# A change to a kernel

A Trainium2 kernel in raw Bass. Each change is traced through the code before it is run; then its result is given, and at the end why.

## The inputs

From the reference program:

~~~python
kernel_name = 'mk_perceiver_d2_seqx_r4_f7acd6'
~~~

The reference program's inputs, by name, type and shape:

~~~text
x: float32 [2, 256, 256]
ctx_1024: float32 [2, 4096, 256]
L0_xattn_Wq: float32 [256, 256]
L0_xattn_bq: float32 [256]
L0_xattn_Wk: float32 [256, 256]
L0_xattn_bk: float32 [256]
L0_attn_Wq: float32 [256, 256]
L0_attn_bq: float32 [256]
L0_attn_Wk: float32 [256, 256]
L0_attn_bk: float32 [256]
L0_attn_Wv: float32 [256, 256]
L0_attn_bv: float32 [256]
L0_attn_Wo: float32 [256, 256]
L0_attn_bo: float32 [256]
L0_attn_beta: float32 [1]
L0_ffn_cn_w1: float32 [256, 256]
L0_ffn_cn_b1: float32 [256]
L0_ffn_cn_w2: float32 [256, 128]
L0_ffn_cn_b2: float32 [128]
L0_ffn_cn_w3: float32 [128, 64]
L0_ffn_cn_b3: float32 [64]
L0_ffn_cn_w4: float32 [64, 1]
L0_ffn_cn_b4: float32 [1]
L0_ffn_gc_w1: float32 [256, 128]
L0_ffn_gc_b1: float32 [128]
L0_ffn_gc_w2: float32 [128, 64]
L0_ffn_gc_b2: float32 [64]
L0_ffn_gc_w3: float32 [64, 1]
L0_ffn_gc_b3: float32 [1]
L0_ffn_adaptive_range: float32 [1]
L1_xattn_Wq: float32 [256, 256]
L1_xattn_bq: float32 [256]
L1_xattn_Wk: float32 [256, 256]
L1_xattn_bk: float32 [256]
L1_xattn_Wv: float32 [256, 256]
L1_xattn_bv: float32 [256]
L1_attn_Q: float32 [16, 64, 256]
L1_attn_K: float32 [16, 64, 256]
L1_attn_VO: float32 [16, 256, 256]
L1_ffn_in_proj_w: float32 [768, 256]
L1_ffn_in_proj_b: float32 [768]
L1_ffn_out_proj_w: float32 [256, 256]
L1_ffn_out_proj_b: float32 [256]
L1_ffn_ln1_g: float32 [256]
L1_ffn_ln1_b: float32 [256]
L1_ffn_ln2_g: float32 [256]
L1_ffn_ln2_b: float32 [256]
L1_ffn_wg: float32 [256, 8]
L1_ffn_w1: float32 [8, 256, 1024]
L1_ffn_b1: float32 [8, 1024]
L1_ffn_w2: float32 [8, 1024, 256]
L1_ffn_b2: float32 [8, 256]
~~~

## The kernel

This version passes the check below. Parts that the changes do not touch are left out, as marked.

~~~python
from contextlib import ExitStack
from itertools import chain
import math
import numpy as np
import concourse.bass as bass
from concourse import mybir
ALU = mybir.AluOpType
ACT = mybir.ActivationFunctionType
AX = mybir.AxisListType
F32 = mybir.dt.float32
F16 = mybir.dt.float16
U32 = mybir.dt.uint32
P = 128
B, SEQ, D = 2, 256, 256
N = B * SEQ
NT = N // P
DC = D // P
KV = 4096
CH = 512
NCH = KV // CH
KT = CH // P
NG = B * NCH
NU = NT
NJ = NU * NCH
SRING = 11
AHEAD = 3
TURN = 2
PRING = 3
EPS = 1e-5
SHIFT = 10 * math.log(2.0)
VO_SCALE = 64.0
SCALES = (1.0 / 32, 1.0 / 16)
# ... lines 33 to 36 left out
FC = FF // P
CYCLES = 3
COLS = ["x_bq0", "x_bq1", "x_bk0", "x_bk1", "y_bq0", "y_bq1", "y_bk0", "y_bk1", "cn_b1_0", "cn_b1_1", "cn_b2",
        "cn_b3", "cn_b4", "gc_b1", "gc_b2", "gc_b3", "beta", "ar", "sgn0", "sgn1", "neghalf"]
COL = {n: i for i, n in enumerate(COLS)}
NORMS = [("x", 0), ("x", 1), ("a", 0), ("f", 0), ("y", 0), ("a", 1), ("f", 1), ("y", 1), ("l", 0), ("l", 1), ("m", 0),
         ("m", 1)]
NORM = {n: i for i, n in enumerate(NORMS)}
POOL_CUTS = NCH
LA_WAIT = 4
def steps_of(order):
    return [(kind, u, c) for kind, u, c0, c1 in order for c in range(c0, c1)]
ORDER = steps_of([step for u in range(0, NU, 2) for step in (
    ("S", u, 0, 8), ("S", u + 1, 0, 3), ("A", u, 0, 4), ("S", u + 1, 3, 8), ("A", u, 4, 8), ("A", u + 1, 0, 8))])
PREP_AT = [0, 1, 2, 3, 4, 5, 6, 8, 11, 14, 16, 23, 25, 27, 29]
SIDE_AT = (
# ... lines 53 to 57 left out
def acc_bank(u):
    return 6 if u % 2 == 0 else 1
def side_banks(what, b=0):
    return (4, 5, 7) if what == "x" else (2, 3, 7) if (what, b) != ("l", 1) else (4, 5, 7)
def side_steps(L, half, steps):
    for _ in range(SIDE_AT[L].count(half)):
        next(steps, None)
def ahead(order, i, n):
    j = i + n
    return order[j][1:] if 0 <= j < len(order) and order[j][0] == "A" else None
def finishes(order, i, n):
    j = i - n
    return order[j][1] if 0 <= j < len(order) and order[j][0] == "A" and order[j][2] == NCH - 1 else None
def build(nc, x, ctx, consts, cols, w_x, w_a, w_ao, b_a, w_f1, w_f2, w_f3, w_f4, w_g1, w_g2, w_g3, w_y, w_yv, b_yv,
          w_l, w_vo, w_in, w_out, rows6, w_gate, w_e1, b_e1, w_e2, b_e2, consts6, out):
    with ExitStack() as stack:
        def sb(name, shape, dt=F32):
            return stack.enter_context(nc.sbuf_tensor(name, shape, dt))
        sems = {}
        def s(name):
            if name not in sems:
                sems[name] = stack.enter_context(nc.semaphore(name))
            return sems[name]
        ps = stack.enter_context(nc.psum_tensor("ps", [P, 8, 512], F32))
        def bank(i, **dims):
            return ps[:, i, :] if not dims else ps[:, i, :].rearrange("p (a b) -> p a b", **dims)
        ctx_nat = sb("ctx_nat", [P, B * KV // P * D])
        ctx_tr = sb("ctx_tr", [P, DC * B * KV])
        arena = sb("arena", [P, 8192])
        work = sb("work", [P, 4096])
        wts = sb("wts", [P, 4224])
        X = sb("X", [P, NT, D])
        pth = sb("pth", [P, 2, CH], F16)
        ptl = sb("ptl", [P, 2, CH], F16)
        qtl = sb("qtl", [P, 2, DC, N], F16)
        const = sb("const", [P, 3, P])
        ident, tri, tris = const[:, 0, :], const[:, 1, :], const[:, 2, :]
# ... lines 95 to 106 left out
        CN = ctx_nat[:, :].bitcast(F16).rearrange("p (t h d) -> p t h d", h=2, d=D)
        CT = ctx_tr[:, :].bitcast(F16).rearrange("p (c h k) -> p c h k", c=DC, h=2)
        S = arena[:, 0:SRING * CH].rearrange("p (n k) -> p n k", n=SRING)
        pt3 = arena[:, SRING * CH:(SRING + 1) * CH].bitcast(F16).rearrange("p (h k) -> p h k", h=2)
        PH, PL = [pth[:, 0], pth[:, 1], pt3[:, 0]], [ptl[:, 0], ptl[:, 1], pt3[:, 1]]
        stage = work[:, 0:2048].rearrange("p (r t d) -> p r t d", r=2, d=D)
        xn = work[:, 2048:2560].rearrange("p (t d) -> p t d", d=D)
        xnT = work[:, 2560:3072].rearrange("p (c n) -> p c n", c=DC)
        qT = work[:, 3072:3584].rearrange("p (c n) -> p c n", c=DC)
        ident16 = work[:, 3584:3648].bitcast(F16)
        on = work[:, 3584:3840]
        onT = work[:, 3840:4096].rearrange("p (c n) -> p c n", c=DC)
        wa = arena[:, 6144:7680].rearrange("p (c n) -> p c n", c=DC)
        wao = arena[:, 7680:8192].rearrange("p (c n) -> p c n", c=DC)
        F2 = work[:, 0:2048].rearrange("p (t f) -> p t f", t=2)
        qk2 = [work[:, 3072:3584], work[:, 2048:2560]]
        v2 = work[:, 3584:4096].rearrange("p (t d) -> p t d", t=2)
        t2 = work[:, 2560:3072]
        s2 = sb("s2", [P, P])
        h1, h2, h3 = work[:, 0:512].rearrange("p (c n) -> p c n", c=2), work[:, 512:768], work[0:64, 768:1024]
        th, cpl, tw = work[:, 1024:1280], work[:, 1280:1536], work[:, 1536:2048].rearrange("p (c n) -> p c n", c=2)
        def cut(a, shape, **dims):
            n = int(np.prod(shape))
            ap = wts[0:P, a:a + n]
            return ap if len(shape) == 1 else ap.rearrange("p (c n) -> p c n", c=shape[0])
        wx = wts[:, 0:1024].rearrange("p (w c n) -> p w c n", w=2, c=DC)
        ba = wts[:, 1024:2048]
        wyv = cut(2048, (DC, D))
        byv = wts[:, 2560:2816]
        wf1 = cut(2816, (DC, D))
        wf2 = cut(3328, (DC, P))
        wf3 = wts[:, 3584:3648]
        wf4 = wts[0:64, 3648:3776]
        wg1 = cut(3776, (DC, P))
        wg2 = wts[:, 4032:4096]
        wg3 = wts[0:64, 4096:4224]
        wl_stage = ctx_nat[:, 0:4096].rearrange("p (j n) -> p j n", j=H5 // 2)
        wl = ctx_nat[:, 4096:8192].bitcast(F16).rearrange("p (j h n) -> p j h n", j=H5 // 2, h=2)
        QK5 = ctx_tr[:, 0:8192].bitcast(F16).rearrange("p (h j i n) -> p h j i n", h=2, j=H5 // 2, i=2)
        xl5 = [a.bitcast(F16).rearrange("p (h t d) -> p h t d", h=2, t=2) for a in (wts[:, 0:512], ctx_tr[:, 12800:13312])]
        xT5 = work[:, 2560:3584].bitcast(F16).rearrange("p (h c n) -> p h c n", h=2, c=DC)
        P5 = ctx_tr[:, 14336:15360].rearrange("p (r t u) -> p r t u", r=2, t=2)
        oT5 = ctx_tr[:, 15360:16384].bitcast(F16).rearrange("p (r h c n) -> p r h c n", r=2, h=2, c=DC)
        vo = arena[:, :].bitcast(F16).rearrange("p (n h c d) -> p n h c d", n=H5, h=2, c=DC)
        vo_stage = work[:, 0:2048].rearrange("p (h c n) -> p h c n", h=4, c=DC)
        nb5, l5 = small[:, 40:44].rearrange("p (r t) -> p r t", r=2), small[:, 44:48].rearrange("p (r t) -> p r t", r=2)
        tail, rest = ctx_tr[:, 12288:16384], arena[:, 4096:8192]
        w1 = ctx_nat[:, :].rearrange("p (e c f) -> p e c f", e=E6, c=DC)
        w2 = [ctx_tr[:, 2048 * e:2048 * e + 2048] if e < 6 else arena[:, 2048 * (e - 6):2048 * (e - 5)] for e in range(E6)]
        w2 = [w.rearrange("p (f n) -> p f n", f=FC) for w in w2]
        w6i = work[:, 0:1536].rearrange("p (c n) -> p c n", c=DC)
        w6o = work[:, 1536:2048].rearrange("p (c n) -> p c n", c=DC)
        r6 = wts[:, 0:2048]
        b6i, b6o, ln1g, ln1b, ln2g, ln2b = (r6[:, a:z] for a, z in ((0, 768), (768, 1024), (1024, 1280), (1280, 1536),
                                                                    (1536, 1792), (1792, 2048)))
        b2r = wts[:, 2816:3840].rearrange("p (g n) -> p g n", g=E6 // 2)
        wgt = wts[:, 3840:3856].rearrange("p (c n) -> p c n", c=DC)
        b1c = wts[:, 3856:3920].rearrange("p (e f) -> p e f", e=E6)
        x0 = tail[:, 0:1024].rearrange("p (t d) -> p t d", t=NT)
        x0T = tail[:, 1024:2048].rearrange("p (c n) -> p c n", c=DC)
        o6 = tail[:, 2048:3072].rearrange("p (t d) -> p t d", t=NT)
        oT6 = tail[:, 3072:4096].rearrange("p (c n) -> p c n", c=DC)
        qkv = ctx_nat[:, 12288:15360].rearrange("p (t n) -> p t n", t=NT)
        prods = [rest[:, 3072:4096], rest[:, 2048:3072]]
        Sm = rest[:, 0:1024].bitcast(F16).rearrange("p (t n) -> p t n", t=NT)
        ST = rest[:, 1024:2048].bitcast(F16).rearrange("p (g n) -> p g n", g=E6 // 2)
        y1 = tail[:, 3072:4096].bitcast(F16).rearrange("p (h t d) -> p h t d", h=2, t=NT)
        disT = tail[:, 2048:3072].rearrange("p (c n) -> p c n", c=DC)
        yy = tail[:, 3072:4096].bitcast(F16).rearrange("p (g h n) -> p g h n", g=E6 // 2, h=2)
        hh = [tail[:, 1024:2048], work[:, 3072:4096]]
        hT = [rest[:, 2048 + 1024 * i:3072 + 1024 * i].rearrange("p (f n) -> p f n", f=FC) for i in range(2)]
        ys = rest[:, 0:256]
        iota, rev, e64 = work[:, 3072:3584], work[:, 3584:3592], work[:, 3592:3600]
        by_batch = lambda a, j: a.rearrange("p c (b t n) -> p c b t n", b=B, t=2)[:, :, :, j, :]
        id16 = s2[:, 0:64].bitcast(F16)
        m_ = work[:, 2560:3072]
        bst4 = m_[:, 0:24].rearrange("p (t k) -> p t k", t=NT)
        mv4 = m_[:, 24:32].rearrange("p (t k) -> p t k", t=NT)
# ... lines 185 to 187 left out
        lg, e8, t8, u8 = (m_[:, 128 + 32 * i:160 + 32 * i].rearrange("p (t e) -> p t e", t=NT) for i in range(4))
        oh = m_[:, 256:272].bitcast(F16).rearrange("p (t e) -> p t e", t=NT)
        ones16, tris16 = (m_[:, 288 + 64 * i:352 + 64 * i].bitcast(F16) for i in range(2))
        x_tiles = x.rearrange("(t p) d -> p t d", p=P)
        ctx_tiles = ctx.rearrange("(g t p) d -> g p t d", p=P, t=KT)
        out_tiles = out.rearrange("(t p) d -> p t d", p=P)
        def queries_times_keys(engine, j):
            q = qkv[:, j:NT:2, 0:256].unsqueeze(2).broadcast_to([P, 2, 2, D])
            k = qkv[:, j:NT:2, 256:512].unsqueeze(1).broadcast_to([P, 2, 2, D])
            return engine.tensor_tensor(prods[j].rearrange("p (l m d) -> p l m d", l=2, m=2), q, k, ALU.mult)
        block = stack.enter_context(nc.Block())
        @block.sync
        def _(sp):
# ... lines 201 to 227 left out
            load_w1 = lambda e: sp.dma_start(w1[:, e], w_e1[e].rearrange("(c p) f -> p c f", p=P)).then_inc(s("w1_in%d" % e), 16)
            load_w2 = lambda e: sp.dma_start(w2[e], w_e2[e].rearrange("(f p) d -> p f d", p=P)).then_inc(s("w2_in%d" % e), 16)
            def load_vo(q):
                if q >= 2:
                    sp.wait_ge(s("vo_hi"), 2 * q - 2)
                    sp.wait_ge(s("vo_lo"), 2 * q - 2)
                sp.dma_start(vo_stage[:, 2 * (q % 2):2 * (q % 2) + 2], w_vo[2 * q:2 * q + 2].rearrange("h (c p) n -> p h c n", p=P))\
                    .then_inc(s("vo_in%d" % (q % 2)), 16)
# ... lines 236 to 249 left out
            sp.wait_ge(s("l_proj"), H5)
            sp.dma_start(work[:, 3072:3600], consts6).then_inc(s("w6_in"), 16)
            for e in range(4):
                load_w1(e)
# ... lines 254 to 269 left out
        def _(pe):
            def turn_norm(what, b):
                k = NORM[what, b]
                pe.wait_ge(s("xn"), k + 1)
                if k == 0:
                    pe.wait_ge(s("const_in"), 32)
                for c in range(DC):
                    for t in range(2):
                        mm = pe.transpose(ps[:, side_banks(what, b)[0], (c * 2 + t) * P:(c * 2 + t + 1) * P],
                                          xn[:, t, c * P:(c + 1) * P], ident)
                mm.then_inc(s("xn_turned"), 1)
# ... lines 281 to 352 left out
            def feed_forward(b):
# ... lines 354 to 359 left out
                for i in range(CYCLES):
# ... lines 361 to 378 left out
                    if i == 0:
                        pe.wait_ge(s("f_gs"), 3 * b + 1)
                        pe.matmul(ps[0:64, 7, 1:2], wg2, g1s, start=True, stop=True).then_inc(s("f_g"), 1)
                    yield
                    pe.wait_ge(s("f_h2"), n + 1)
                    pe.matmul(ps[0:64, 3, SEQ:2 * SEQ], wf3, h2, start=True, stop=True).then_inc(s("f_3"), 1)
                    if i == 0:
                        pe.wait_ge(s("f_gs"), 3 * b + 2)
                        pe.wait_ge(s("wrep"), 2)
                        pe.matmul(ps[:, 7, 2:3], wg3, g2s[0:64, :], start=True, stop=True).then_inc(s("f_g"), 1)
                    yield
                    pe.wait_ge(s("f_h3"), n + 1)
                    if i == 0:
                        pe.wait_ge(s("f_gs"), 3 * b + 3)
                    pe.matmul(ps[:, 7, SEQ:2 * SEQ], wf4, h3, start=True, stop=True).then_inc(s("f_4"), 1)
                    yield
                    yield
# ... lines 396 to 401 left out
            def side(b):
                yield from linear_attention(b)
                yield from feed_forward(b)
                yield from project("y", b)
# ... lines 406 to 438 left out
            def turn(L, u, c):
                j = L * NJ + u * NCH + c
                pe.wait_ge(s("exp"), j + 1)
                if j >= 2:
                    pe.wait_ge(s("pt_hi"), j - 1)
                    pe.wait_ge(s("pt_lo"), j - 1)
                else:
                    pe.wait_ge(s("qt_lo"), B)
                for i in range(KT):
                    mm = pe.transpose(ps[:, 4 + j % 2, i * P:(i + 1) * P], S[:, (j) % SRING, i * P:(i + 1) * P], ident)
                mm.then_inc(s("pt"), 1)
# ... lines 450 to 466 left out
            def finish_turn(u):
                pe.wait_ge(s("y_on"), u + 1)
                if u:
                    pe.wait_ge(s("acc_free"), NU + u)
                for c in range(DC):
                    mm = pe.transpose(ps[:, 6, c * P:(c + 1) * P], on[:, c * P:(c + 1) * P], ident)
                mm.then_inc(s("y_onT_ps"), 1)
            def finish_v(u):
                pe.wait_ge(s("y_onT"), u + 1)
                pe.wait_ge(s("wyv_in"), 32)
                for c in range(DC):
                    mm = pe.matmul(ps[:, 6, D:2 * D], onT[:, c, :], wyv[:, c, :], start=(c == 0), stop=(c == DC - 1))
                mm.then_inc(s("y_v"), 1)
# ... lines 480 to 500 left out
            def enter_low_rank():
                yield
                yield
                turn_norm("l", 0)
                for _ in range(1 + H5 // 2):
                    yield
# ... lines 507 to 536 left out
                def turn5(i):
                    pe.wait_ge(s("l_norm"), i + 1)
                    if i >= 2:
                        pe.wait_ge(s("l_pt_lo"), i - 1)
                    for u in range(2):
                        for t in range(2):
                            mm = pe.transpose(ps[:, 2 + i % 2, (2 * u + t) * P:(2 * u + t + 1) * P],
                                              P5[:, i % 2, t, u * P:(u + 1) * P], ident)
                    mm.then_inc(s("l_pt"), 1)
# ... lines 546 to 559 left out
                def out5(i):
                    h, b = i % H5, i // H5
                    pe.wait_ge(s("l_ot_lo"), i + 1)
                    pe.wait_ge(s("vo_lo"), h + 1)
                    for t in range(2):
                        for c in range(DC):
                            for n, (oh, vh) in enumerate(((0, 0), (0, 1), (1, 0))):
                                mm = pe.matmul(ps[:, 6 + b, t * D:(t + 1) * D], oT5[:, i % 2, oh, c, t * P:(t + 1) * P],
                                               vo[:, h, vh, c, :], start=(h == 0 and t == 0 and c == 0 and n == 0),
                                               stop=(h == H5 - 1 and c == DC - 1 and n == 2), skip_group_check=True)
                    mm.then_inc(s("l_vo"), 1)
# ... lines 571 to 584 left out
            def turn_pair(src, j, n0, name):
                for c in range(DC):
                    for b in range(B):
                        mm = pe.transpose(ps[:, n0 + j, (c * 2 + b) * P:(c * 2 + b + 1) * P],
                                          src[:, 2 * b + j, c * P:(c + 1) * P], ident)
                mm.then_inc(s(name), 1)
            def turn_latents(b, to):
                pe.wait_ge(s("xn"), NORM["m", b] + 1)
                for c in range(DC):
                    for t in range(2):
                        mm = pe.transpose(ps[:, to, (c * 2 + t) * P:(c * 2 + t + 1) * P], x0[:, 2 * b + t, c * P:(c + 1) * P], ident)
                mm.then_inc(s("xn_turned"), 1)
# ... lines 597 to 633 left out
            def experts():
# ... lines 635 to 645 left out
                pe.wait_ge(s("id16"), 1)
                pe.matmul(ps[:, 7, 0:NT * E6], tris16, oh.rearrange("p t e -> p (t e)"), start=True, stop=False, skip_group_check=True)
                for k in range(1, NT):
                    mm = pe.matmul(ps[:, 7, k * E6:NT * E6], ones16, oh[:, 0:NT - k, :].rearrange("p t e -> p (t e)"),
                                   start=False, stop=(k == NT - 1), skip_group_check=True)
                mm.then_inc(s("m_cum"), 1)
                pe.wait_ge(s("m_y1_lo"), 2)
                pe.wait_ge(s("id16"), 1)
                for t in range(NT):
                    pe.wait_ge(s("m_S"), t + 1)
                    for c in range(DC):
                        for h in range(2):
                            mm = pe.matmul(ps[:, c, :], y1[:, h, t, c * P:(c + 1) * P], Sm[:, t, :], start=(t == 0 and h == 0),
                                           stop=(t == NT - 1 and h == 1))
                        if t == NT - 1:
                            mm.then_inc(s("m_dis_ps"), 1)
                for g in range(E6 // 2):
                    to = ps[:, 2 + g, 0:SEQ].bitcast(F16)
                    for t in range(NT):
                        mm = pe.transpose(to[:, t * P:(t + 1) * P], Sm[:, t, g * P:(g + 1) * P], id16)
                    mm.then_inc(s("m_ST_ps"), 1)
                def hidden(g):
                    if g == 0:
                        pe.wait_ge(s("m_dis"), 2)
                    else:
                        pe.wait_ge(s("m_h"), 2 * g)
                    for e in (2 * g, 2 * g + 1):
                        pe.wait_ge(s("w1_in%d" % e), 16)
                        o = 64 * (e % 2)
                        for f in range(2):
                            for c in range(DC):
                                mm = pe.matmul(ps[o:o + 64, f, :], disT[:, c, e * CAP:(e + 1) * CAP],
                                               w1[:, e, c, f * 512:(f + 1) * 512], start=(c == 0), stop=(c == DC - 1))
                    mm.then_inc(s("m_h_ps"), 1)
                def turn_hidden(g):
                    pe.wait_ge(s("m_h"), 2 * g + 2)
                    if g == 0:
                        pe.wait_ge(s("m_ST"), 4)
                    else:
                        pe.wait_ge(s("m_hT"), 2 * g)
                    for f in range(FC):
                        mm = pe.transpose(ps[:, 2 + f // 4, (f % 4) * P:(f % 4 + 1) * P], hh[g % 2][:, f * P:(f + 1) * P], ident)
                    mm.then_inc(s("m_hT_ps"), 1)
                def down(g):
                    if g:
                        pe.wait_ge(s("m_y"), g)
                    for half, e in ((0, 2 * g), (0, 2 * g + 1), (1, 2 * g), (1, 2 * g + 1)):
                        pe.wait_ge(s("m_hT"), 2 * g + 1 + half)
                        pe.wait_ge(s("w2_in%d" % e), 16)
                        o = 64 * (e % 2)
                        for f in range(half * FC // 2, (half + 1) * FC // 2):
                            mm = pe.matmul(ps[o:o + 64, 4, 0:D], hT[g % 2][:, f, o:o + 64], w2[e][:, f, :],
                                           start=(f == 0), stop=(f == FC - 1), skip_group_check=True)
                    mm.then_inc(s("m_y_ps"), 1)
                def combine(g):
                    pe.wait_ge(s("m_y"), g + 1)
                    for b in range(B):
                        for t in (2 * b, 2 * b + 1):
                            for h in range(2):
                                mm = pe.matmul(ps[:, 6 + b, (t % 2) * D:(t % 2 + 1) * D], ST[:, g, t * P:(t + 1) * P], yy[:, g, h],
                                               start=(g == 0 and t % 2 == 0 and h == 0), stop=(g == E6 // 2 - 1 and h == 1),
                                               skip_group_check=True)
                        if g == E6 // 2 - 1:
                            mm.then_inc(s("m_comb"), 1)
                G = E6 // 2
                hidden(0)
                for g in range(G):
                    turn_hidden(g)
                    if g + 1 < G:
                        hidden(g + 1)
                    down(g)
                    if g:
                        combine(g - 1)
                combine(G - 1)
            first = project("x", 0)
            for _ in range(4):
                next(first)
# ... lines 723 to 731 left out
        def _(act):
            def project(what, b):
                k = (what == "y") * B + b
                yield
                yield
                yield
                yield
                act.wait_ge(s("px_qt"), k + 1)
                if k >= 2:
                    act.wait_ge(s("score"), (b + 1) * 2 * NCH)
                act.activation(qtl[:, 0, :, b * SEQ:(b + 1) * SEQ], bank(7, a=DC), ACT.Copy).then_inc(s("qt_hi"), 1)
                yield
            def linear_attention(b):
# ... lines 745 to 801 left out
            def side(b):
                yield from linear_attention(b)
                yield from feed_forward(b)
                yield from project("y", b)
            def cut_hi(g):
                act.wait_ge(s("ctx_in%d" % (g % 2)), 16 * (g // 2 + 1))
                act.activation(CN[:, g * KT:(g + 1) * KT, 0, :], stage[:, g % 2], ACT.Copy).then_inc(s("ctx_hi"), 1)
            def prep_out(g):
                act.wait_ge(s("ctT_ps"), g + 1)
                act.activation(CT[:, :, 0, g * CH:(g + 1) * CH],
                               ps[:, 2, :].bitcast(F16).rearrange("p (c k) -> p c k", c=DC), ACT.Copy).then_inc(s("ctT_hi"), 1)
            def exp(L, u, c):
                j = L * NJ + u * NCH + c
                if c == 0:
                    act.wait_ge(s("ebias"), L * NU + u + 1)
                    act.wait_ge(s("score_copied"), L * NJ + (u + 1) * NCH)
                act.activation(S[:, j % SRING, :], S[:, j % SRING, :], ACT.Exp, bias=ebias[:, u:u + 1],
                               scale=SCALES[L], accum_out=ls[:, u, c:c + 1]).then_inc(s("exp"), 1)
            def pt_hi(L, u, c):
                j = L * NJ + u * NCH + c
                act.wait_ge(s("pt"), j + 1)
                if j >= PRING:
                    act.wait_ge(s("av"), j - PRING + 1)
                act.activation(PH[j % PRING], ps[:, 4 + j % 2, :], ACT.Copy).then_inc(s("pt_hi"), 1)
            def score_copy(L, u, c):
                n = L * NJ + u * NCH + c
                act.wait_ge(s("score"), n + 1)
                if n >= SRING:
                    act.wait_ge(s("pt"), n - SRING + 1)
                act.activation(S[:, n % SRING, :], ps[:, n % 2, :], ACT.Copy).then_inc(s("score_copied"), 1)
# ... lines 832 to 849 left out
            def x_hi(b):
                act.wait_ge(s("xn"), NORM["l", b] + 1)
                act.activation(xl5[b][:, 0], xn, ACT.Copy).then_inc(s("l_x_hi"), 1)
            def xT_hi(b):
                act.wait_ge(s("xn_turned"), NORM["l", b] + 1)
                act.activation(xT5[:, 0, :, b * SEQ:(b + 1) * SEQ], bank(side_banks("l", b)[0], a=DC), ACT.Copy).then_inc(s("l_xT_hi"), 1)
            def enter_low_rank():
                yield
                yield
                x_hi(0)
                xT_hi(0)
                yield
                for j in range(H5 // 2):
                    act.wait_ge(s("wl_in%d" % (j // 2)), 16)
                    act.activation(wl[:, j, 0], wl_stage[:, j], ACT.Copy).then_inc(s("wl_hi"), 1)
                    yield
            def low_rank_attention():
                def vo_hi(h):
                    act.wait_ge(s("vo_in%d" % (h // 2 % 2)), 16 * (h // 4 + 1))
                    act.activation(vo_stage[:, h % 4], vo_stage[:, h % 4], ACT.Copy, scale=VO_SCALE).then_inc(s("vo_scaled"), 1)
                    act.wait_ge(s("vo_scaled"), h + 1)
                    act.activation(vo[:, h, 0], vo_stage[:, h % 4], ACT.Copy).then_inc(s("vo_hi"), 1)
                act.wait_ge(s("av"), 2 * NJ)
                for b in range(B):
                    cols = slice(b * SEQ, (b + 1) * SEQ)
                    for j in range(H5 // 2):
                        n = b * (H5 // 2) + j
                        act.wait_ge(s("l_proj"), n + 1)
                        act.activation(QK5[:, 0, j, :, cols], bank(n % 4, a=2), ACT.Copy).then_inc(s("l_hi"), 1)
                        if n == 2:
                            x_hi(1)
                            xT_hi(1)
                        if n in (7, 9, 11):
                            vo_hi((n - 7) // 2)
                def exp5(i):
                    act.wait_ge(s("l_max"), i + 1)
                    if i >= 2:
                        act.wait_ge(s("l_pt"), i - 1)
                    for t in range(2):
                        act.activation(P5[:, i % 2, t, :], ps[:, i % 2, t * SEQ:(t + 1) * SEQ], ACT.Exp, bias=nb5[:, i % 2, t:t + 1],
                                       scale=1.0 / 16, accum_out=l5[:, i % 2, t:t + 1]).then_inc(s("l_exp"), 1)
                def hi5(i):
                    act.wait_ge(s("l_pt"), i + 1)
                    if i >= 2:
                        act.wait_ge(s("l_pv"), i - 1)
                    act.activation(pth[:, i % 2, :], ps[:, 2 + i % 2, :], ACT.Copy).then_inc(s("l_pt_hi"), 1)
                def oT(i):
                    act.wait_ge(s("l_pv"), i + 1)
                    if i >= 2:
                        act.wait_ge(s("l_vo"), i - 1)
                    act.activation(oT5[:, i % 2, 0], bank(4 + i % 2, a=DC), ACT.Copy).then_inc(s("l_ot_hi"), 1)
                for i in range(2 * H5 + 4):
                    if i < 2 * H5:
                        exp5(i)
                    if 0 <= i - 2 < 2 * H5:
                        hi5(i - 2)
                    if 0 <= i - 3 < 2 * H5:
                        oT(i - 3)
                    if i + 3 < H5:
                        vo_hi(i + 3)
            def last_part():
                def y_hi(g):
                    act.wait_ge(s("m_ys"), g + 1)
                    act.activation(yy[:, g, 0], ys, ACT.Copy).then_inc(s("m_y_hi"), 1)
# ... lines 914 to 929 left out
                for g in (0, 2):
                    act.wait_ge(s("m_ST_ps"), g + 1)
                    act.activation(ST[:, g, :], ps[:, 2 + g, 0:SEQ].bitcast(F16), ACT.Copy).then_inc(s("m_ST"), 1)
                for g in range(E6 // 2):
                    act.wait_ge(s("m_h_ps"), g + 1)
# ... lines 935 to 940 left out
            C = lambda name, n=P: col[0:n, COL[name]:COL[name] + 1]
# ... lines 942 to 955 left out
        def _(pool):
            def layernorm(what, b):
                pool.wait_ge(s("var"), NORM[what, b] + 1)
                nh = col[:, COL["neghalf"]:COL["neghalf"] + 1].broadcast_to([P, 2])
                pool.tensor_tensor(rstd[:, :], mv[:, :, 1], nh, ALU.pow).then_inc(s("rstd"), 1)
            def linear_attention(b):
                layernorm("a", b)
                for t in range(2):
                    n = 2 * b + t
                    pool.wait_ge(s("a_soft"), n + 1)
                    f4 = F2[:, t, :].rearrange("p (h a d) -> p h a d", a=D2, d=D2)
                    k4 = qk2[t][:, D:2 * D].rearrange("p (h a) -> p h a", a=D2).unsqueeze(3).broadcast_to([P, H2, D2, D2])
                    v4 = v2[:, t, :].rearrange("p (h d) -> p h d", d=D2).unsqueeze(2).broadcast_to([P, H2, D2, D2])
                    pool.tensor_tensor(f4, k4, v4, ALU.mult).then_inc(s("a_F"), 1)
# ... lines 970 to 997 left out
            for k, pair in enumerate((slice(0, NT, 2), slice(1, NT, 2), slice(0, 2), slice(2, 4))):
                pool.wait_ge(s("m_var"), k + 1)
                pool.tensor_tensor(rstd4[:, pair], mv4[:, pair, 1], nh, ALU.pow).then_inc(s("m_rstd"), 1)
        @block.vector
        def _(dve):
            steps = [0]
            def link(ins):
                steps[0] += 1
                ins.then_inc(s("dve_chain"), 1)
                dve.wait_ge(s("dve_chain"), steps[0])
            told = {}
            def publish(ins, name):
                told[name] = told.get(name, 0) + 1
                ins.then_inc(s(name), 1)
                dve.wait_ge(s(name), told[name])
            C = lambda name, n=P: col[0:n, COL[name]:COL[name] + 1]
            def layernorm(what, b, to=None):
                k = NORM[what, b]
                to = xn if to is None else to
# ... lines 1017 to 1023 left out
                link(last)
                dve.tensor_scalar(mv[:, :, 1], mv[:, :, 1], EPS, None, ALU.add).then_inc(s("var"), 1)
                yield
                dve.wait_ge(s("rstd"), k + 1)
# ... lines 1028 to 1033 left out
            def turned(what, b):
                k = NORM[what, b]
                dve.wait_ge(s("xn_turned"), k + 1)
                dve.tensor_copy(xnT, bank(side_banks(what)[0], a=DC)).then_inc(s("xnT"), 1)
            def project(what, b):
                k = (what == "y") * B + b
# ... lines 1040 to 1112 left out
            def feed_forward(b):
# ... lines 1114 to 1120 left out
                dve.wait_ge(s("xnT"), NORM["f", b] + 1)
                dve.tensor_reduce(gsum, xnT, AX.X, ALU.add).then_inc(s("f_sum"), 1)
                yield
                for i in range(CYCLES):
# ... lines 1125 to 1141 left out
            def side(b):
                yield from linear_attention(b)
                yield from feed_forward(b)
                yield from project("y", b)
            def cut_lo(g):
                if g >= POOL_CUTS:
                    return
                dve.wait_ge(s("ctx_in%d" % (g % 2)), 16 * (g // 2 + 1))
                dve.wait_ge(s("ctx_hi"), g + 1)
                dve.tensor_tensor(CN[:, g * KT:(g + 1) * KT, 1, :], stage[:, g % 2], CN[:, g * KT:(g + 1) * KT, 0, :],
                                  ALU.subtract).then_inc(s("ctx_lo"), 1)
            def prep_out(g):
                dve.wait_ge(s("ctT_ps"), g + 1)
                dve.tensor_copy(CT[:, :, 1, g * CH:(g + 1) * CH].bitcast(U32),
                                ps[:, 3, :].bitcast(U32).rearrange("p (c k) -> p c k", c=DC)).then_inc(s("ctT_lo"), 1)
            def score_max(L, u, c):
                n = L * NJ + u * NCH + c
                dve.wait_ge(s("score_copied"), n + 1)
                dve.tensor_reduce(mx[:, u, c:c + 1], S[:, n % SRING, :], AX.X, ALU.max).then_inc(s("score_max"), 1)
                if c < NCH - 1:
                    return
                dve.wait_ge(s("score_max"), n + 1)
                link(dve.tensor_reduce(mrow[:, u:u + 1], mx[:, u, :], AX.X, ALU.max))
                link(dve.tensor_scalar(negb[:, u:u + 1], mrow[:, u:u + 1], rq[:, u:u + 1], -SCALES[L], ALU.add, ALU.mult))
                if L:
                    dve.wait_ge(s("exp"), (u + 1) * NCH)
                dve.tensor_tensor(ebias[:, u:u + 1], negb[:, u:u + 1], rqs[:, u:u + 1], ALU.add).then_inc(s("ebias"), 1)
            def pt_lo(L, u, c):
                j = L * NJ + u * NCH + c
                dve.wait_ge(s("pt_hi"), j + 1)
                dve.tensor_tensor(PL[j % PRING], ps[:, 4 + j % 2, :], PH[j % PRING], ALU.subtract).then_inc(s("pt_lo"), 1)
            def finish(L, u):
                dve.wait_ge(s("exp"), L * NJ + (u + 1) * NCH)
                link(dve.tensor_reduce(lsum[:, u:u + 1], ls[:, u, :], AX.X, ALU.add))
                link(dve.reciprocal(rl[:, u:u + 1], lsum[:, u:u + 1]))
                dve.wait_ge(s("av"), L * NJ + (u + 1) * NCH)
# ... lines 1178 to 1181 left out
                else:
                    if u:
                        dve.wait_ge(s("y_onT_ps"), u)
                    link(dve.tensor_scalar(on, ps[:, acc_bank(u), 0:D], rl[:, u:u + 1], None, ALU.mult))
                    dve.scalar_tensor_tensor(on, ps[:, acc_bank(u), D:2 * D], rl[:, u:u + 1], on, ALU.mult, ALU.add).then_inc(s("y_on"), 1)
            def finish_turn(u):
                dve.wait_ge(s("y_onT_ps"), u + 1)
                dve.tensor_copy(onT, ps[:, 6, 0:D].rearrange("p (c n) -> p c n", c=DC)).then_inc(s("y_onT"), 1)
            def finish_v(u):
                dve.wait_ge(s("y_v"), u + 1)
                dve.wait_ge(s("wyv_in"), 32)
                xs = X[:, u, :]
                link(dve.tensor_tensor(xs, xs, ps[:, 6, D:2 * D], ALU.add))
                publish(dve.tensor_tensor(xs, xs, byv, ALU.add), "acc_free")
            def attend(L, side_of):
                order = ORDER
                for i, (kind, u, c) in enumerate(order):
# ... lines 1199 to 1208 left out
                    elif c == NCH - 1:
                        finish(L, u)
                    if L == 1 and finishes(order, i, 1) is not None:
                        finish_turn(finishes(order, i, 1))
                    if L == 1 and finishes(order, i, 2) is not None:
                        finish_v(finishes(order, i, 2))
                    if L == 1 and i + 1 == len(order):
# ... lines 1216 to 1220 left out
            def x_lo(b):
                dve.wait_ge(s("l_x_hi"), b + 1)
                dve.tensor_tensor(xl5[b][:, 1], xn, xl5[b][:, 0], ALU.subtract).then_inc(s("l_x_lo"), 1)
            def x_turned(b):
                dve.wait_ge(s("l_xT_hi"), b + 1)
                cols = slice(b * SEQ, (b + 1) * SEQ)
                dve.tensor_tensor(xT5[:, 1, :, cols], bank(side_banks("l", b)[0], a=DC), xT5[:, 0, :, cols], ALU.subtract)\
                    .then_inc(s("xnT"), 1)
            def enter_low_rank():
                yield from layernorm("l", 0)
                yield
                x_turned(0)
                yield
                x_lo(0)
                for _ in range(H5 // 2):
                    yield
            def low_rank_attention():
                dve.wait_ge(s("l_x_lo"), 1)
                for _ in layernorm("l", 1):
                    pass
                for b in range(B):
                    cols = slice(b * SEQ, (b + 1) * SEQ)
                    for j in range(H5 // 2):
                        n = b * (H5 // 2) + j
                        dve.wait_ge(s("l_hi"), n + 1)
                        dve.tensor_tensor(QK5[:, 1, j, :, cols], bank(n % 4, a=2), QK5[:, 0, j, :, cols], ALU.subtract)\
                            .then_inc(s("l_lo"), 1)
                        if n == 2:
                            x_lo(1)
                            x_turned(1)
                def max5(i):
                    dve.wait_ge(s("l_score%d" % (i % 2)), i // 2 + 1)
                    link(dve.tensor_reduce(nb5[:, i % 2, :], bank(i % 2, a=2), AX.X, ALU.max))
                    dve.tensor_scalar(nb5[:, i % 2, :], nb5[:, i % 2, :], -1.0 / 16, None, ALU.mult).then_inc(s("l_max"), 1)
                def lo5(i):
                    dve.wait_ge(s("l_pt_hi"), i + 1)
                    dve.tensor_tensor(ptl[:, i % 2, :], ps[:, 2 + i % 2, :], pth[:, i % 2, :], ALU.subtract)\
                        .then_inc(s("l_pt_lo"), 1)
                def norm5(i):
                    dve.wait_ge(s("l_exp"), 2 * i + 2)
                    link(dve.reciprocal(l5[:, i % 2, :], l5[:, i % 2, :]))
                    for t in range(2):
                        o = dve.tensor_scalar(P5[:, i % 2, t, :], P5[:, i % 2, t, :], l5[:, i % 2, t:t + 1], 1024.0, ALU.mult, ALU.mult)
                    o.then_inc(s("l_norm"), 1)
                def leave(b):
                    dve.wait_ge(s("l_vo"), (b + 1) * H5)
                    xs = X[:, 2 * b:2 * b + 2, :]
                    publish(dve.scalar_tensor_tensor(xs, bank(6 + b, a=2), 1.0 / (1024 * VO_SCALE), xs, ALU.mult, ALU.add), "x5")
                def enter_last():
                    leave(0)
                    yield
                    yield from layernorm("m", 0, x0[:, 0:2, :])
                    yield
                    dve.wait_ge(s("xn_turned"), NORM["m", 0] + 1)
                    dve.tensor_copy(x0T[:, :, 0:SEQ], bank(6, a=DC)).then_inc(s("m_xT"), 1)
                    yield
                    dve.wait_ge(s("w6_in"), 16 * 14)
                    for n in range(4):
# ... lines 1279 to 1283 left out
                def oT_lo(i):
                    dve.wait_ge(s("l_ot_hi"), i + 1)
                    dve.tensor_tensor(oT5[:, i % 2, 1], bank(4 + i % 2, a=DC), oT5[:, i % 2, 0], ALU.subtract)\
                        .then_inc(s("l_ot_lo"), 1)
                for i in range(2 * H5 + 3):
# ... lines 1289 to 1296 left out
                    if i >= H5 + 4:
                        next(early, None)
                leave(1)
            def norm_stats(a, k, tiles):
                for t in tiles:
                    o = dve.bn_stats(bst4[:, t, :], a[:, t, :])
                link(o)
                for t in tiles:
                    o = dve.bn_aggr(mv4[:, t, :], bst4[:, t, :])
                link(o)
                pair = slice(tiles[0], tiles[1] + 1, tiles[1] - tiles[0])
                dve.tensor_scalar(mv4[:, pair, 1], mv4[:, pair, 1], EPS, None, ALU.add).then_inc(s("m_var"), 1)
            def norm_apply(a, k, tiles, g, to, beta):
                for t in tiles:
                    o = dve.scalar_tensor_tensor(a[:, t, :], a[:, t, :], mv4[:, t, 0:1], g, ALU.subtract, ALU.mult)
                link(o)
                dve.wait_ge(s("m_rstd"), k + 1)
                for t in tiles:
                    o = dve.scalar_tensor_tensor(to[:, t, :], a[:, t, :], rstd4[:, t:t + 1], beta(t), ALU.mult, ALU.add)
                return o
            def last_attention():
# ... lines 1318 to 1323 left out
                dve.wait_ge(s("xn_turned"), NORM["m", 1] + 1)
                dve.tensor_copy(x0T[:, :, SEQ:2 * SEQ], bank(3, a=DC)).then_inc(s("m_xT"), 1)
                dve.wait_ge(s("m_qkv0"), 4)
                def qkv_out(j):
                    dve.wait_ge(s("m_qkv_ps"), j + 1)
                    publish(dve.tensor_tensor(qkv[:, 2 + j, :], ps[:, 4 * j:4 * j + 2, :].rearrange("p b n -> p (b n)")[:, 0:768],
                                              b6i, ALU.add), "m_qkv")
                def scores6(j):
                    link(dve.tensor_reduce(sc[:, j].rearrange("p l m h -> p (l m h)"), prods[j].rearrange("p (g d) -> p g d", d=HD6),
                                           AX.X, ALU.add))
                    both = smx[:, j].unsqueeze(2).broadcast_to([P, 2, 2, H6])
                    link(dve.tensor_tensor(smx[:, j], sc[:, j, :, 0, :], sc[:, j, :, 1, :], ALU.max))
                    publish(dve.tensor_tensor(sc[:, j], sc[:, j], both, ALU.subtract), "m_sub")
# ... lines 1337 to 1369 left out
            def experts():
# ... lines 1371 to 1391 left out
                for t in range(NT):
                    dve.tensor_scalar(Sm[:, t, :], iota, slot[:, t:t + 1], None, ALU.is_equal).then_inc(s("m_S"), 1)
                dve.wait_ge(s("m_exp8"), 1)
                link(dve.tensor_reduce(gate, e8, AX.X, ALU.add))
# ... lines 1396 to 1403 left out
                G = E6 // 2
                def h_out(g):
                    dve.wait_ge(s("m_h_ps"), g + 1)
                    dve.wait_ge(s("m_h"), 2 * g + 1)
                    if g >= 2:
                        dve.wait_ge(s("m_hT_ps"), g - 1)
                    dve.tensor_copy(hh[g % 2][:, 512:1024], ps[:, 1, :]).then_inc(s("m_h"), 1)
                def hT_out(g):
                    dve.wait_ge(s("m_hT_ps"), g + 1)
                    for f in range(2):
                        bias = b1c[:, 2 * g:2 * g + 2, 4 * f:4 * f + 4].rearrange("p e f -> p f e").unsqueeze(3)\
                            .broadcast_to([P, 4, 2, 64])
                        dve.tensor_tensor(hT[g % 2][:, 4 * f:4 * f + 4, :].rearrange("p f (e n) -> p f e n", e=2),
                                          ps[:, 2 + f, :].rearrange("p (f e n) -> p f e n", f=4, e=2), bias, ALU.add)\
                            .then_inc(s("m_hT"), 1)
                def y_out(g):
                    dve.wait_ge(s("m_y_ps"), g + 1)
                    publish(dve.tensor_tensor(ys, ps[:, 4, 0:D], b2r[:, g, :], ALU.add), "m_ys")
                    dve.wait_ge(s("m_y_hi"), g + 1)
                    dve.tensor_tensor(yy[:, g, 1], ys, yy[:, g, 0], ALU.subtract).then_inc(s("m_y"), 1)
# ... lines 1424 to 1445 left out
            dve.tensor_scalar(cB, C("ar"), 0.3, None, ALU.mult)
            dve.tensor_scalar(b3h, C("gc_b3"), 0.5, None, ALU.mult).then_inc(s("halves"), 1)
            first = project("x", 0)
            for _ in range(3):
# ... lines 1450 to 1461 left out
def chunked(w):
    return w.reshape(-1, P, w.shape[-1]).transpose(1, 0, 2)
# ... lines 1464 to 1499 left out
def kernel(**inputs):
    import concourse.bacc as bacc
    from concourse.bass_utils import run_bass_kernel_spmd as run
    arrays = lay_out(**{k: np.asarray(v) for k, v in inputs.items()})
    nc = bacc.Bacc("TRN2", target_bir_lowering=False, num_devices=1)
    args = {n: nc.dram_tensor("in_" + n, a.shape, mybir.dt.from_np(a.dtype), kind="ExternalInput").ap() for n, a in arrays.items()}
    out = nc.dram_tensor("out", (N, D), F32, kind="ExternalOutput").ap()
    build(nc, out=out, **args)
    r = run(nc, [{"in_" + n: a for n, a in arrays.items()}], core_ids=[0])
    return r.results[0]["out"].reshape(B, SEQ, D)
~~~

## The check

Each version is built for the chip and then run in the instruction-level simulator with its race detector on. The run must end, and the outputs must be finite and agree with the reference within bounds. A version can fail by a data race, a semaphore race, a deadlock, NaN or inf, wrong values, a read of memory that it has not written, or a refusal by the build. The simulator fills memory that was never written with NaN and refuses most reads of bytes that still belong to an earlier tile. The race detector takes semaphore waits and drains, with what follows from them, as order. Queue order serves between TensorE's matmuls and transposes, except in the row-tile case below; on another engine it does not order a compute instruction's write after an earlier compute instruction's read, whatever the distance. It also counts as data races, when nothing orders them, two engines on one PSUM bank and 32-partition quadrant, reads included; two matmuls from different row tiles of one tiling mode into one bank and quadrant; and two Pool instructions in which different Q7 cores both read or both write the same 16 partitions, the cores being counted from each operand's start partition. A wait on an engine's compute instruction covers its earlier compute instructions. Most reads of SBUF or PSUM bytes last written under another tensor's name are refused, padding included.

## Change 1, to the kernel above

~~~diff
--- before.py
+++ after.py
@@ -149,6 +149,7 @@
         oT5 = ctx_tr[:, 15360:16384].bitcast(F16).rearrange("p (r h c n) -> p r h c n", r=2, h=2, c=DC)
         vo = arena[:, :].bitcast(F16).rearrange("p (n h c d) -> p n h c d", n=H5, h=2, c=DC)
         vo_stage = work[:, 0:2048].rearrange("p (h c n) -> p h c n", h=4, c=DC)
+        neg5 = work[:, 2048:2560].bitcast(F16).rearrange("p (r t u) -> p r t u", r=2, t=2)
         nb5, l5 = small[:, 40:44].rearrange("p (r t) -> p r t", r=2), small[:, 44:48].rearrange("p (r t) -> p r t", r=2)
         tail, rest = ctx_tr[:, 12288:16384], arena[:, 4096:8192]
         w1 = ctx_nat[:, :].rearrange("p (e c f) -> p e c f", e=E6, c=DC)
@@ -669,11 +670,13 @@
                         pe.wait_ge(s("m_dis"), 2)
                     else:
                         pe.wait_ge(s("m_h"), 2 * g)
-                    for e in (2 * g, 2 * g + 1):
+                    pair = (2 * g, 2 * g + 1)
+                    for e in pair:
                         pe.wait_ge(s("w1_in%d" % e), 16)
-                        o = 64 * (e % 2)
-                        for f in range(2):
-                            for c in range(DC):
+                    for f in range(2):
+                        for c in range(DC):
+                            for e in pair:
+                                o = 64 * (e % 2)
                                 mm = pe.matmul(ps[o:o + 64, f, :], disT[:, c, e * CAP:(e + 1) * CAP],
                                                w1[:, e, c, f * 512:(f + 1) * 512], start=(c == 0), stop=(c == DC - 1))
                     mm.then_inc(s("m_h_ps"), 1)
@@ -689,13 +692,16 @@
                 def down(g):
                     if g:
                         pe.wait_ge(s("m_y"), g)
-                    for half, e in ((0, 2 * g), (0, 2 * g + 1), (1, 2 * g), (1, 2 * g + 1)):
+                    pair = (2 * g, 2 * g + 1)
+                    for e in pair:
+                        pe.wait_ge(s("w2_in%d" % e), 16)
+                    for half in range(2):
                         pe.wait_ge(s("m_hT"), 2 * g + 1 + half)
-                        pe.wait_ge(s("w2_in%d" % e), 16)
-                        o = 64 * (e % 2)
                         for f in range(half * FC // 2, (half + 1) * FC // 2):
-                            mm = pe.matmul(ps[o:o + 64, 4, 0:D], hT[g % 2][:, f, o:o + 64], w2[e][:, f, :],
-                                           start=(f == 0), stop=(f == FC - 1), skip_group_check=True)
+                            for e in pair:
+                                o = 64 * (e % 2)
+                                mm = pe.matmul(ps[o:o + 64, 4, 0:D], hT[g % 2][:, f, o:o + 64], w2[e][:, f, :],
+                                               start=(f == 0), stop=(f == FC - 1), skip_group_check=True)
                     mm.then_inc(s("m_y_ps"), 1)
                 def combine(g):
                     pe.wait_ge(s("m_y"), g + 1)
@@ -882,7 +888,7 @@
                         if n in (7, 9, 11):
                             vo_hi((n - 7) // 2)
                 def exp5(i):
-                    act.wait_ge(s("l_max"), i + 1)
+                    act.wait_ge(s("l_max"), 2 * i + 2)
                     if i >= 2:
                         act.wait_ge(s("l_pt"), i - 1)
                     for t in range(2):
@@ -1250,8 +1256,9 @@
                             x_turned(1)
                 def max5(i):
                     dve.wait_ge(s("l_score%d" % (i % 2)), i // 2 + 1)
-                    link(dve.tensor_reduce(nb5[:, i % 2, :], bank(i % 2, a=2), AX.X, ALU.max))
-                    dve.tensor_scalar(nb5[:, i % 2, :], nb5[:, i % 2, :], -1.0 / 16, None, ALU.mult).then_inc(s("l_max"), 1)
+                    for t in range(2):
+                        dve.tensor_scalar(neg5[:, i % 2, t, :], ps[:, i % 2, t * SEQ:(t + 1) * SEQ], -1.0 / 16, 3.0e38, ALU.mult, ALU.min,
+                                          accum_out=nb5[:, i % 2, t:t + 1]).then_inc(s("l_max"), 1)
                 def lo5(i):
                     dve.wait_ge(s("l_pt_hi"), i + 1)
                     dve.tensor_tensor(ptl[:, i % 2, :], ps[:, 2 + i % 2, :], pth[:, i % 2, :], ALU.subtract)\
~~~

### Trace

1. The hunks in order.
- Hunk 1 adds `neg5 = work[:, 2048:2560].bitcast(F16)`, viewed as (p, r=2, t=2, u). 512 fp32 columns become 1024 fp16, so u = 256.
- Hunk 2 reorders the loops of `hidden(g)`: both `w1_in` waits come first, then f, c, e. Banks 0 and 1, output partitions 0-63 and 64-127.
- Hunk 3 reorders `down(g)`: both `w2_in` waits first, then half, f, e. Bank 4, columns 0:D.
- Hunk 4 changes the wait of `exp5` to `l_max >= 2*i+2`.
- Hunk 5 replaces reduce plus scale in `max5` by two `tensor_scalar` with ops mult and min, `accum_out=nb5[:, i%2, t:t+1]`, each incrementing `l_max`.

2. `hidden(g)`, the accumulation flags. For f=0 the order is now (c0,e even), (c0,e odd), (c1,e even), (c1,e odd). Two groups are open at once in bank 0: partitions 0-63 and 64-127. Does one group's start clear the other's bits? The Trainium skill's PSUM page states the zero region as the bank times the 32-partition quadrants written. Even e writes quadrants 0-1 and odd e quadrants 2-3, so the groups are independent. Each group has its start at c=0 and its stop at c=1.

3. `hidden(g)`, row and column tiles. `disT[:, c, ...]` spans 128 partitions of contraction, so both matmuls are in the same row tile and differ only in column tile (0 and 64). The race clause on different row tiles does not apply. Could a check on open groups refuse the interleave? These matmuls have no `skip_group_check`; in the code before, the groups in one bank were sequential. Elsewhere the flag accompanies groups that share quadrants or open groups in overlapping zero regions: `out5`, `combine` and the `tris16` cumulation all start once for several column ranges. In `down` the old order already had (half 0, e even), (half 0, e odd), (half 1, e even): two groups open at once in bank 4 on different partitions, with the flag. In `hidden` none is given. In the dispatch matmuls, without the flag, c=0 and c=1 interleave across t in banks 0 and 1, so open groups in different banks are accepted. Whether a check works per bank or per zero region is not printed; by the hardware rule the zero regions here are disjoint in partitions, so a check that follows the rule finds nothing.

4. `hidden(g)`, the semaphores. `mm.then_inc(s("m_h_ps"), 1)` is on the last matmul, f=1, c=1, e odd. MATMULs complete in program order, so it covers all eight. For g=0 the count is 1, for g=3 with G=4 it is 4 (`b2r` has E6//2 groups; w1 holds 8 experts of 2048). The waits `w1_in0` and `w1_in1` are now both ahead of the first matmul. Could that deadlock? `load_w1` depends on SP waits such as `l_proj` for e<4; the later ones are in left-out lines, yet the old order waited for both before `m_h_ps`, and nothing between the two old waits incremented a semaphore. No new cycle.

5. `down(g)`. For half=0 PE waits `m_hT >= 2g+1`, runs f 0..3 for both e; for half=1 it waits `m_hT >= 2g+2`, f 4..7. The start is f==0 for each e, the stop f==7. Even e writes quadrants 0-1, odd e quadrants 2-3 of bank 4. `w2_in` waits precede `m_hT`; old order waited both before half 1. No increment sat on those matmuls except the last. Column sums per partition half are unchanged in order of f, so results match. lhsT `hT[g%2][:, f, o:o+64]` is 128 partitions by 64 columns: one row tile.

6. `exp5`'s count. `max5(i)` now increments `l_max` twice, so after trip i the total is 2i+2. Trip 0: wait 2; trip 1: wait 4; the last, i = 2*H5-1: 4*H5. Does another wait on `l_max` exist? The printed lines show `exp5` only. PE's `scores5` is left out; it presumably gates the reuse of a score bank on another count, and it cannot be read. A surviving `l_max` wait with the old count would be met earlier than intended; no printed line has one.

7. `max5`'s arithmetic. Before: nb5 = -max(score)/16. Now: per element score * (-1/16), and the accumulator takes a reduction by op1. With op1 = min, the accumulator is min(-score/16) = -max(score)/16. Is the reduction by op1? The Trainium skill's Vector pages mention an accumulator output but not which op folds. The choice of min with 3.0e38 as a neutral scalar fits an accumulator that folds with op1. The sign agrees: `exp5` uses `bias=nb5[...]` with scale 1/16. Scaling by a power of two is exact, so nb5 is the same value.

8. `neg5`'s fp16 output. Elements are score*(-1/16). Is the accumulator rounded to fp16? The destination nb5 is in `small`, fp32, and compute is fp32 internal. Overflow in fp16 would need a score/16 above 65504; scores after a layernorm are far below. The elements are never read anyway.

9. Whose bytes are `work[:, 2048:2560]`? The names are `xn` (2048:2560) and `qk2[1]`. All belong to the tensor `work`, so no other tensor's name. `xn` is used in this part: `x_hi(1)` on ACT and `x_lo(1)` on DVE read `xn` for batch 1. When does `neg5` first write? In `max5(0)`, on DVE, after the projection loop. `x_lo(1)` is a DVE read of `xn` at n=2, incrementing `l_x_lo`; `x_hi(1)` is an ACT read incrementing `l_x_hi`. A queue does not order a later write after an earlier read on DVE, so is there an order by semaphore?

10. The order for `x_hi(1)`: `x_lo(1)` waits `l_x_hi >= 2` on DVE, so DVE has ACT's read behind it. For `x_lo(1)`'s own read: `max5(0)` waits `l_score0 >= 1`, from PE. PE's score matmuls need QK5 hi and lo, the last at n = H5-1 with `l_lo`. A wait on an engine's compute instruction covers its earlier compute instructions; `l_lo` for n=3 and above is on DVE after `x_lo(1)`. Scores of batch 0 need n 0..H5/2-1. vo_hi is called at n = 7, 9, 11, so the loop reaches n=11 and H5 >= 12; H5//2 exceeds 3, so some `l_lo` past n=2 precedes the scores. Also the `x_turned(1)` product feeds batch 1's projections through `xnT`. PE's own transpose read of `xn` for ("l",1) precedes, in PE order, the score matmuls that raise `l_score0`, and ACT's `xT_hi(1)` consumed it.

11. Is anything else in columns 2048:2560 at this time? `vo_stage` is 0:2048, `xT5` 2560:3584, consts6 loads 3072:3600 after `l_proj`. `w6i`/`w6o` end at 2048. `m_` starts at 2560. Later `layernorm("m", b, x0[...])` writes to x0, not `xn`. `hh[1]` is 3072:4096. So no later user of 2048:2560 is printed; some SP loads are left out.

12. WAW of `neg5` on DVE. `max5(i)` and `max5(i+2)` write the same slot. Between them `max5(i+2)` waits `l_score%d`, whose score matmul overwrites bank i%2 only after ACT's `exp5(i)` read, which waited `l_max >= 2i+2`. So it covers the earlier writes. The two t writes are disjoint, 256 fp16 each.

13. nb5 across trips: `exp5(i)` reads nb5[i%2]; `max5(i+2)` rewrites it after the score for i+2, which must follow `exp5(i)` since the bank is the same. The old code had that need too, and PE's gate is on the bank's reader. The two accumulators write different columns t. Removed `link` guarded only the in-place scale.

14. Bank conflict: `max5(i)` reads bank i%2 in two instructions; ACT's `exp5(i)` reads the same bank. With wait 2i+2 both DVE reads are complete first. Operand legality: PSUM source, fp16 SBUF output, fp32 accumulator column, immediates finite. One PSUM input. Low-precision accumulation: the accumulator is fp32; the fp16 elementwise output is not an accumulation.

15. Weighing. The riskiest new access is the `neg5` write over `xn`, closed by `l_score0`'s chain through `l_lo` after `x_lo(1)`. The interleave in `hidden` without `skip_group_check` is the remaining doubt; disjoint quadrants answer it. The forecast is a pass.

Verdict before the run: it passes the check (chance of passing: 76 in 100).

### Result

The version passed the check.

## Why change 1 passed

A near version failed with a data race:

~~~text
PsumBankConflict: PSUM bank conflict (core 0): Activation READ(ps) and the earlier DVE READ(ps) both use PSUM bank 0, partitions 0-31, and nothing orders them: the earlier instruction is DVE instruction #442 and engine Activation is only synchronized with DVE instructions through #441.
[cut]
~~~

From that version to this one:

~~~diff
--- before.py
+++ after.py
@@ -889,8 +889,8 @@
                             vo_hi((n - 7) // 2)
                 def exp5(i):
+                    act.wait_ge(s("l_max"), 2 * i + 2)
                     if i >= 2:
                         act.wait_ge(s("l_pt"), i - 1)
                     for t in range(2):
-                        act.wait_ge(s("l_max"), 2 * i + t + 1)
                         act.activation(P5[:, i % 2, t, :], ps[:, i % 2, t * SEQ:(t + 1) * SEQ], ACT.Exp, bias=nb5[:, i % 2, t:t + 1],
                                        scale=1.0 / 16, accum_out=l5[:, i % 2, t:t + 1]).then_inc(s("l_exp"), 1)
~~~

The easiest break was the split of `max5(i)`'s PSUM read into two DVE instructions. Both read PSUM bank `i % 2`, one per half `t`, and each increments `l_max`. `exp5(i)` on Activation reads that same bank. The two halves are different columns, but columns do not separate engines: the check counts two engines on one bank and 32-partition quadrant as a race, reads included, and the Trainium skill's PSUM page reports the hardware error for the same pairing.

The line that keeps it right is `act.wait_ge(s("l_max"), 2 * i + 2)`, placed before the `t` loop. After trip i the count is 2i+2, so both DVE reads are complete before the first Exp.

The near version waited inside the loop for `2 * i + t + 1`. At t=0 that is 2i+1, which covers only the first `tensor_scalar`; the second could still be reading the bank. The message fits: Activation READ against DVE READ on bank 0, the earlier one DVE instruction #442, with Activation synchronized only through #441. The two are likely the t=1 and t=0 `tensor_scalar` of one `max5` trip, since the message does not name them.

The trace in hindsight. The forecast was right. Step 14 decided it: the wait for 2i+2 puts both DVE reads before Activation's; step 6 has the counts (2, 4, 4*H5).

Step 15's "riskiest new access is the `neg5` write over `xn`" is a ranking, and that access held; the near version shows only that the `max5` bank reads were an easy place to break.

Steps 6 and 13 leaned on PE's left-out `scores5` ("presumably gates"), and step 7 guessed that op1 is the accumulator's fold. The pass settles for the simulator the open doubt on `hidden` and the `neg5` bytes. It does not settle the fold: `norm5` divides by `l5`, the sum of the same exponentials, so another shift that overflows nothing could give the same weights.

To carry over. When one PSUM read is split into several that each increment a semaphore, check that another engine's first access to that bank waits for the last increment, even if it touches only columns already finished.
